# Starting the first group's row-max pass earlier: stack 0 loads moved ahead of the last batch's stores, four score banks for the first group, and the waits reworked to match

A Trainium2 kernel in raw Bass, reviewed for correctness before it was run.

## The reference

~~~python
import numpy as np
import jax
import jax.numpy as jnp
def _softmax(x, axis=-1):
    return jax.nn.softmax(x, axis=axis)
def _gelu(x):
    return jax.nn.gelu(x, approximate=True)
def _silu(x):
    return jax.nn.silu(x)
def _sigmoid(x):
    return jax.nn.sigmoid(x)
def _layernorm(x, axis=-1, eps=1e-05):
    m = jnp.mean(x, axis=axis, keepdims=True)
    v = jnp.var(x, axis=axis, keepdims=True)
    return (x - m) / jnp.sqrt(v + eps)
def _scatter_add(tgt, idx, src, axis=0):
    return tgt.at[idx].add(src)
def _segment_sum(src, seg, n):
    return jax.ops.segment_sum(src, seg, n)
kernel_name = 'mk_adaln_d1_jaxref_r4_08ee38'
def setup_inputs(seed: int=0):
    np.random.seed(seed)
    _w = jnp.asarray
    def _L0_attn_setup():
        import jax, jax.numpy as jnp
        import numpy as np
        B, T, E, H = (1, 512, 256, 16)
        HD = E // H
        key = jax.random.key(seed)
        ks = jax.random.split(key, 8)
        s = 0.02
        mk = lambda k, sh: jax.random.normal(k, sh, jnp.float32) * s
        return {'x': jax.random.normal(ks[0], (B, T, E), jnp.float32), 'wq': mk(ks[1], (E, E)), 'bq': jnp.zeros((E,), jnp.float32), 'wk': mk(ks[2], (E, E)), 'bk': jnp.zeros((E,), jnp.float32), 'wv': mk(ks[3], (E, E)), 'bv': jnp.zeros((E,), jnp.float32), 'wg': mk(ks[4], (E, E)), 'bg': jnp.zeros((E,), jnp.float32), 'wo': mk(ks[5], (E, E)), 'bo': jnp.zeros((E,), jnp.float32), 'wd': mk(ks[6], (H, E)), 'bd': jnp.zeros((H,), jnp.float32), 'gamma': jnp.ones((E,), jnp.float32), 'beta': jnp.zeros((E,), jnp.float32)}
    _L0_attn_in = _L0_attn_setup()
    def _L0_ffn_setup():
        import jax, jax.numpy as jnp
        import numpy as np
        D, H, O, E, TOPK = (256, 1024, 256, 8, 2)
        B, S = (4, 256)
        key = jax.random.key(seed)
        ks = jax.random.split(key, 12)
        std = 0.02
        return {'hidden_states': jax.random.normal(ks[0], (B, S, D), dtype=jnp.float32), 'norm_weight': jnp.ones((D,), dtype=jnp.float32), 'router_w': jax.random.normal(ks[1], (E, D), dtype=jnp.float32) * std, 'sw1': jax.random.normal(ks[2], (D, H), dtype=jnp.float32) * (1.0 / np.sqrt(D)), 'sb1': jnp.zeros((H,), dtype=jnp.float32), 'sw2': jax.random.normal(ks[3], (H, O), dtype=jnp.float32) * (1.0 / np.sqrt(H)), 'sb2': jnp.zeros((O,), dtype=jnp.float32), 'ew1': jax.random.normal(ks[4], (E, D, H), dtype=jnp.float32) * (1.0 / np.sqrt(D)), 'eb1': jnp.zeros((E, H), dtype=jnp.float32), 'ew2': jax.random.normal(ks[5], (E, H, O), dtype=jnp.float32) * (1.0 / np.sqrt(H)), 'eb2': jnp.zeros((E, O), dtype=jnp.float32)}
    _L0_ffn_in = _L0_ffn_setup()
    _L0_c = _w((lambda *s: np.random.randn(*s).astype(np.float32) * 0.05)(4, 256))
    _L0_wmod = _w((lambda *s: np.random.randn(*s).astype(np.float32) * 0.05)(256, 6 * 256) * 256 ** (-0.5))
    _d = {'L0_attn_x': _L0_attn_in['x'], 'L0_attn_wq': _L0_attn_in['wq'], 'L0_attn_bq': _L0_attn_in['bq'], 'L0_attn_wk': _L0_attn_in['wk'], 'L0_attn_bk': _L0_attn_in['bk'], 'L0_attn_wv': _L0_attn_in['wv'], 'L0_attn_bv': _L0_attn_in['bv'], 'L0_attn_wg': _L0_attn_in['wg'], 'L0_attn_bg': _L0_attn_in['bg'], 'L0_attn_wo': _L0_attn_in['wo'], 'L0_attn_bo': _L0_attn_in['bo'], 'L0_attn_wd': _L0_attn_in['wd'], 'L0_attn_bd': _L0_attn_in['bd'], 'L0_attn_gamma': _L0_attn_in['gamma'], 'L0_attn_beta': _L0_attn_in['beta'], 'L0_ffn_norm_weight': _L0_ffn_in['norm_weight'], 'L0_ffn_router_w': _L0_ffn_in['router_w'], 'L0_ffn_sw1': _L0_ffn_in['sw1'], 'L0_ffn_sb1': _L0_ffn_in['sb1'], 'L0_ffn_sw2': _L0_ffn_in['sw2'], 'L0_ffn_sb2': _L0_ffn_in['sb2'], 'L0_ffn_ew1': _L0_ffn_in['ew1'], 'L0_ffn_eb1': _L0_ffn_in['eb1'], 'L0_ffn_ew2': _L0_ffn_in['ew2'], 'L0_ffn_eb2': _L0_ffn_in['eb2'], 'L0_c': _L0_c, 'L0_wmod': _L0_wmod}
    _x0 = _d['L0_attn_x']
    _d['L0_attn_x'] = jax.random.normal(jax.random.fold_in(jax.random.key(seed), 1), (4, 1024, 256), dtype=_x0.dtype)
    del _x0
    return _d
def reference(L0_attn_x, L0_attn_wq, L0_attn_bq, L0_attn_wk, L0_attn_bk, L0_attn_wv, L0_attn_bv, L0_attn_wg, L0_attn_bg, L0_attn_wo, L0_attn_bo, L0_attn_wd, L0_attn_bd, L0_attn_gamma, L0_attn_beta, L0_ffn_norm_weight, L0_ffn_router_w, L0_ffn_sw1, L0_ffn_sb1, L0_ffn_sw2, L0_ffn_sb2, L0_ffn_ew1, L0_ffn_eb1, L0_ffn_ew2, L0_ffn_eb2, L0_c, L0_wmod):
    def _L0_attn_ref(x, wq, bq, wk, bk, wv, bv, wg, bg, wo, bo, wd, bd, gamma, beta):
        import jax, jax.numpy as jnp
        import numpy as np
        B, T, E, H = (1, 512, 256, 16)
        HD = E // H
        Bx, Tx, Ex = x.shape
        scale = jnp.sqrt(jnp.asarray(HD, jnp.float32))
        def proj(w, b):
            return (x @ w.T + b).reshape(Bx, Tx, H, HD).transpose(0, 2, 1, 3)
        Q, K, V = (proj(wq, bq), proj(wk, bk), proj(wv, bv))
        inv_freq = 1.0 / 10000.0 ** (jnp.arange(0, HD, 2, dtype=jnp.float32) / HD)
        freqs = jnp.arange(Tx, dtype=jnp.float32)[:, None] * inv_freq[None, :]
        emb = jnp.concatenate([freqs, freqs], axis=-1)
        cos, sin = (jnp.cos(emb), jnp.sin(emb))
        def rope(t):
            x1, x2 = (t[..., ::2], t[..., 1::2])
            t_rot = jnp.stack([-x2, x1], axis=-1).reshape(t.shape)
            return t * cos + t_rot * sin
        Q, K = (rope(Q), rope(K))
        scores = jnp.einsum('bhqd,bhkd->bhqk', Q, K) / scale
        pd = jax.nn.sigmoid(x.mean(axis=1) @ wd.T + bd)
        log_decay = jnp.log(1.0 - jnp.exp2(-5.0 - 8.0 * pd))
        idx = jnp.arange(Tx)
        pos_diff = jnp.clip(idx[None, :] - idx[:, None], 0, None).astype(jnp.float32)
        scores = scores + pos_diff[None, None] * log_decay[:, :, None, None]
        attn = jax.nn.softmax(scores, axis=-1)
        out = jnp.einsum('bhqk,bhkd->bhqd', attn, V).transpose(0, 2, 1, 3).reshape(Bx, Tx, Ex)
        og = out.reshape(Bx, Tx, H, HD)
        mu = og.mean(axis=(1, 3), keepdims=True)
        var = ((og - mu) ** 2).mean(axis=(1, 3), keepdims=True)
        on = ((og - mu) / jnp.sqrt(var + 1e-05)).reshape(Bx, Tx, Ex) * gamma + beta
        gate = jax.nn.silu(x @ wg.T + bg)
        return gate * on @ wo.T + bo
    def _L0_ffn_ref(hidden_states, norm_weight, router_w, sw1, sb1, sw2, sb2, ew1, eb1, ew2, eb2):
        import jax, jax.numpy as jnp
        import numpy as np
        D, H, O, E, TOPK = (256, 1024, 256, 8, 2)
        B, S = (4, 256)
        b, s, d = hidden_states.shape
        var = jnp.mean(jnp.square(hidden_states), axis=-1, keepdims=True)
        normed = hidden_states * jax.lax.rsqrt(var + 1e-08) * norm_weight
        shared = jnp.maximum(normed @ sw1 + sb1, 0.0) @ sw2 + sb2
        flat = normed.reshape(-1, d)
        T = flat.shape[0]
        probs = jax.nn.sigmoid(flat @ router_w.T)
        scores, idx = jax.lax.top_k(probs, TOPK)
        w = scores / (jnp.sum(scores, axis=-1, keepdims=True) + 1e-06)
        comb = jnp.zeros((T, E), dtype=flat.dtype)
        comb = comb.at[jnp.arange(T)[:, None], idx].add(w)
        h = jnp.maximum(jnp.einsum('td,edh->teh', flat, ew1) + eb1[None, :, :], 0.0)
        eo = jnp.einsum('teh,eho->teo', h, ew2) + eb2[None, :, :]
        routed = jnp.einsum('teo,te->to', eo, comb)
        return shared + routed.reshape(b, s, -1)
    x = L0_attn_x
    mod = (_silu(L0_c) @ L0_wmod).reshape(L0_c.shape[0], 6, 1, -1)
    sa, ca, ga, sb, cb, gb = (mod[:, 0], mod[:, 1], mod[:, 2], mod[:, 3], mod[:, 4], mod[:, 5])
    ga = (2 * (ga >= 0) - 1) * jnp.maximum(jnp.abs(ga), 0.25)
    gb = (2 * (gb >= 0) - 1) * jnp.maximum(jnp.abs(gb), 0.25)
    h = _layernorm(x, axis=-1) * (1 + ca) + sa
    x = x + ga * _L0_attn_ref(h, L0_attn_wq, L0_attn_bq, L0_attn_wk, L0_attn_bk, L0_attn_wv, L0_attn_bv, L0_attn_wg, L0_attn_bg, L0_attn_wo, L0_attn_bo, L0_attn_wd, L0_attn_bd, L0_attn_gamma, L0_attn_beta)
    h = _layernorm(x, axis=-1) * (1 + cb) + sb
    x = x + gb * _L0_ffn_ref(h, L0_ffn_norm_weight, L0_ffn_router_w, L0_ffn_sw1, L0_ffn_sb1, L0_ffn_sw2, L0_ffn_sb2, L0_ffn_ew1, L0_ffn_eb1, L0_ffn_ew2, L0_ffn_eb2)
    return x
_drawn_inputs = setup_inputs
def setup_inputs(seed=0):
    import zlib
    import numpy as np
    out = dict(_drawn_inputs(seed))
    spreads = {'L0_attn_bq': (0.0, 0.8),
     'L0_attn_bk': (0.0, 0.8),
     'L0_attn_bv': (0.0, 0.296),
     'L0_attn_bg': (0.0, 0.761),
     'L0_attn_bo': (0.0, 0.1),
     'L0_attn_bd': (0.0, 0.8),
     'L0_attn_gamma': (1.0, 0.6),
     'L0_attn_beta': (0.0, 0.8),
     'L0_ffn_norm_weight': (1.0, 0.2),
     'L0_ffn_sb1': (0.0, 0.464),
     'L0_ffn_sb2': (0.0, 0.307),
     'L0_ffn_eb1': (0.0, 0.67),
     'L0_ffn_eb2': (0.0, 0.471)}
    factors = {'L0_attn_wq': 8.0,
     'L0_attn_wk': 8.0,
     'L0_attn_wv': 8.0,
     'L0_attn_wg': 2.878,
     'L0_attn_wo': 2.724,
     'L0_attn_wd': 47.741}
    for name, (base, spread) in spreads.items():
        noise = np.random.default_rng([zlib.crc32(name.encode()), seed]).standard_normal(out[name].shape)
        drawn = base * np.exp(spread * noise) if base else spread * noise
        out[name] = jnp.asarray(drawn.astype(out[name].dtype))
    for name, factor in factors.items():
        out[name] = (out[name] * factor).astype(out[name].dtype)
    return out
~~~

## The kernel before

This version passed the check below.

Parts that the change does not touch are left out, as marked.

~~~python
from contextlib import ExitStack
import numpy as np
import concourse.bass as bass
from concourse import mybir
F32 = mybir.dt.float32
BF16 = mybir.dt.bfloat16
I32 = mybir.dt.int32
U32 = mybir.dt.uint32
ALU = mybir.AluOpType
ACT = mybir.ActivationFunctionType
AX = mybir.AxisListType
P = 128
B, T, E = 4, 1024, 256
H = 16
HD = E // H
NT = B * T // P
TB = T // P
KC = E // P
NE = 8
HID = 1024
HC = HID // P
GH = 4
HG = H // GH
NG = B * HG
QH = T // 512
LN2 = float(np.log(2.0))
Q_PART = [0, 0, 1, 1, 0, 2]
K_PART = [0, 1, 0, 1, 2, 0]
ROWS_QK = 16 * len(Q_PART)
ROW_M = ROWS_QK
ROWS_NEAR = ROWS_QK + 1
N_EXT = 9
ROWS_FAR = ROWS_NEAR + N_EXT
STEPS = 2 * QH * TB
BLOCKS = STEPS // 2
NMAX = GH * TB * 2
MSEQ = NMAX + 1
PRING = 8
PLACES = 4 * BLOCKS - 5
OPEN = 1
SLOTS = 2 * B * T + NE * P
NTILE = SLOTS // P
def constants():
# ... lines 44 to 59 left out
    eidx = np.broadcast_to(np.tile(np.arange(NE) - NE, NT).astype(f), (P, NT * NE)).copy()
# ... lines 61 to 67 left out
ORDER = [0, 1, 2, 3, 16] + list(range(4, 16))
PROJECTED = {j: n + 1 for n, j in enumerate(ORDER)}
# ... lines 70 to 84 left out
def build(nc, a, out, dbg=None, upto=99):
    ctx = ExitStack()
    with ctx:
        def sb(name, shape, dt=F32):
            return ctx.enter_context(nc.sbuf_tensor(name, shape, dt))
        def sem(name):
            return ctx.enter_context(nc.semaphore(name))
        def dram(name, shape, dt=F32):
            return nc.dram_tensor(name, shape, dt).ap() if not dbg else nc.dram_tensor(name, shape, dt, kind="ExternalOutput").ap()
        qkS = dram("qkS", [B, 2, 3, E, T], BF16)
        qeS = dram("qeS", [B, N_EXT, H, T], BF16)
        vS = dram("vS", [B, P, TB, H * 32])
        gS = dram("gS", [B, E, T])
        oS = dram("oS", [B, E, T])
        ldS = dram("ldS", [B, H, TB])
        sS = dram("sS", [B, H, T])
        rS = dram("rS", [B, H, T])
        nS = dram("nS", [B * T, E])
        yS = dram("yS", [2 * B * T + SLOTS, E])
        bank = [ctx.enter_context(nc.psum_tensor(f"bank{i}", [P, 512], F32)) for i in range(4, 8)]
        score_ps = [ctx.enter_context(nc.psum_tensor(f"score{i}", [P, 2, 512], F32)) for i in range(2)]
        low = [score_ps[0][:, 0, :], score_ps[0][:, 1, :], score_ps[1][:, 0, :], score_ps[1][:, 1, :]]
        hib = [t[:, :] for t in bank]
        max_ps = hib[0:2]
        out_ps = hib[2:4]
        X = sb("X", [P, NT, E])
        W = sb("W", [P, NE, 2, 2048])
        ident = sb("ident", [P, P])
        ones = sb("ones", [P, P])
        relu_t = sb("relu_t", [P, P])
        head_avg = sb("head_avg", [P, P])
        wT = sb("wT", [P, 5, KC, E])
        rows = sb("rows", [P, 4, B, E])
        modT = sb("modT", [P, 4, B])
        smallT = sb("smallT", [P, 56 + NE * HC])
        fcol = sb("fcol", [P, 12])
        bv_row = sb("bv_row", [P, E])
        bo_row = sb("bo_row", [P, E])
        mv1 = sb("mv1", [P, NT, 2])
        rst1 = sb("rst1", [P, NT])
        st6 = sb("st6", [P, NT, 6])
        tmpA = sb("tmpA", [P, NT])
        tmpB = sb("tmpB", [P, NT])
        LDb = sb("LDb", [P, B * H])
        def region(e, k, n, dt=F32):
            ap = W[:, :, :, :].rearrange("p e w x -> p (e w x)")[:, e * 4096 + k:e * 4096 + k + n]
            return ap if dt == F32 else ap.bitcast(dt)
        stackQ = [region(4 + i, 0, 2048, BF16).rearrange("p (h t) -> p h t", h=GH) for i in range(4)]
        stackK = [region(4 + i, 2048, 2048, BF16).rearrange("p (h t) -> p h t", h=GH) for i in range(4)]
        ctx1 = ExitStack()
        if True:
            with ctx1:
                def sb1(name, shape, dt=F32):
                    return ctx1.enter_context(nc.sbuf_tensor(name, shape, dt))
# ... lines 139 to 150 left out
        OT = region(4, 0, 2048).rearrange("p (c t) -> p c t", c=KC)
        GT = region(4, 2048, 2048).rearrange("p (c t) -> p c t", c=KC)
        RB = region(5, 0, 2048).rearrange("p (c t) -> p c t", c=KC)
# ... lines 154 to 156 left out
        HT = region(7, 0, 4096).rearrange("p (c t) -> p c t", c=HC)
        GT2 = OT
        U = wT[:, 0:2, :, :].rearrange("p w c e -> p w (c e)")
# ... lines 160 to 174 left out
        LG = sb("LG", [P, NT, NE])
# ... lines 176 to 203 left out
        CUM = region(4, 2304, 256).rearrange("p (e t) -> p e t", e=NE)
# ... lines 205 to 221 left out
        TC = 8
# ... lines 223 to 226 left out
        QF, RF = (region(4, 2960 + 64 * i, 64).rearrange("p (k t) -> p k t", k=2) for i in range(2))
        POSI, QI, RI = (region(4, 3088 + 64 * i, 64, I32).rearrange("p (k t) -> p k t", k=2) for i in range(3))
# ... lines 229 to 231 left out
        WG = mv1[:, :, :].rearrange("p t k -> p k t")
        ET = sb("ET", [P, 80], I32)
        TIX = st_words[:, 0:NTILE].bitcast(I32)
        DIX = st_words[:, NTILE:2 * NTILE].bitcast(I32)
        GI = sb("GI", [P, 4], I32)
        DI = sb("DI", [P, 4], I32)
# ... lines 238 to 242 left out
        XT = [misc[:, 2 + i, :].rearrange("p (c t) -> p c t", c=KC) for i in range(2)]
# ... lines 244 to 264 left out
        s_qkev = sem("qk_copied")
        s_vev = sem("v_copied")
        s_gate = sem("gate_made")
        s_cosm = sem("rope_cos_part")
# ... lines 269 to 271 left out
        s_p2 = sem("part2")
        s_p3 = sem("part3")
        s_pout = sem("parts_stored")
        s_gout = sem("gate_stored")
        s_vout = sem("v_stored")
        s_mean = sem("h_mean")
        s_z16 = sem("decay_logit")
        s_zb = sem("decay_z")
        s_e16 = sem("decay_exp")
        s_pd = sem("decay_pd")
        s_ld = sem("log_decay")
        s_qe = sem("decay_rows")
        s_qeo = sem("decay_rows_stored")
        s_ldo = sem("log_decay_stored")
        s_ldb = sem("log_decay_loaded")
        s_kx = sem("key_rows_loaded")
        s_stk = [sem(f"stack_loaded{i}") for i in range(4)]
        s_vld = [sem(f"v_loaded{i}") for i in range(2)]
        s_mm = sem("max_scores")
        s_mx = sem("max_taken")
        s_mc = sem("max_combined")
        s_mrow = sem("max_row_placed")
        s_s = sem("scores_made")
        s_exp = sem("exp_done")
        s_dect = sem("decay_tables")
        s_dec = sem("decay_applied")
        s_pv = sem("pv_done")
        s_oev = sem("out_copied")
        s_od = [sem(f"out_stored{i}") for i in range(2)]
        s_sums = sem("sums_loaded")
        s_inv = sem("sums_inverted")
# ... lines 303 to 360 left out
        N_W, N_CST = 10, 15
# ... lines 362 to 373 left out
        def _(sp):
            for opened in (s_ldo, s_pout, s_gout, s_vout, s_qeo, s_od[0], s_od[1], s_mrow):
                sp.nop().then_inc(opened, OPEN)
            def first(dst, src):
                sp.dma_start(dst, src).then_inc(s_w, 16)
            def cst(dst, src):
                sp.dma_start(dst, src, allow_slow_non_contiguous=True).then_inc(s_cst, 16)
            def load_x(b):
                sp.dma_start(X[:, TB * b:TB * b + TB, :], a["L0_attn_x"][b].rearrange("(t p) e -> p t e", p=P)).then_inc(s_x[b], 16)
# ... lines 383 to 392 left out
            for i, w in enumerate(("bq", "bk", "bg", "gamma", "beta")):
                col = (0, 2, 4, 8, 10)[i]
                cst(fcol[:, col:col + KC], a["L0_attn_" + w].rearrange("(c p) -> p c", p=P))
            cst(cosT, a["c_cos"])
            cst(sinT, a["c_sin"])
            cst(bv_row[:, :], a["L0_attn_bv"].unsqueeze(0).broadcast_to([P, E]))
            cst(bd16[:, :], a["L0_attn_bd"].unsqueeze(1))
            cst(eight, a["c_eight"])
            cst(qrow, a["c_qrow"])
            cst(bo_row[:, :], a["L0_attn_bo"].unsqueeze(0).broadcast_to([P, E]))
            cst(relu_t[:, :], a["c_relu"])
            cst(head_avg[:, :], a["c_head"])
            cst(sb1c[:, :], a["L0_ffn_sb1"].rearrange("(c p) -> p c", p=P))
            load_x(2)
            load_x(3)
            with sp.Fori(0, B) as b:
                for c in range(4):
                    w, oc = c // 2, c % 2
                    sp.wait_ge(s_p3, OPEN + 4 * b + c + 1)
                    sp.dma_start(qkS[bass.ds(b, 1), w, :, P * oc:P * oc + P, :].rearrange("o k p t -> p (o k) t"),
                                 pb[:, c, :, :]).then_inc(s_pout, 16)
                sp.wait_ge(s_gate, OPEN + 4 * b + 4)
                for oc in range(KC):
                    sp.dma_start(gS[bass.ds(b, 1), P * oc:P * oc + P, :].rearrange("o p t -> p (o t)"),
                                 gz[:, 2 * oc:2 * oc + 2, :].rearrange("p n t -> p (n t)")).then_inc(s_gout, 16)
                sp.wait_ge(s_vev, OPEN + 4 * b + 4)
                sp.dma_start(vS[bass.ds(b, 1), :, :, :].rearrange("o p t c -> p (o t) c"),
                             Vx.rearrange("p t h c -> p t (h c)")).then_inc(s_vout, 16)
                sp.wait_ge(s_ld, b + 1)
                sp.dma_start(ldS[bass.ds(b, 1), :, :].rearrange("o h q -> (h q) o"), lt[:, 8:9]).then_inc(s_ldo, 16)
                sp.wait_ge(s_qe, OPEN + b + 1)
                for r0, r1, src in ((0, 3, 0), (3, 6, 0), (6, 9, 3)):
                    sp.dma_start(qeS[bass.ds(b, 1), r0:r1, :, :].rearrange("o r h (q x) -> (h q) (o r) x", x=P),
                                 qeb[:, src:src + 3, :]).then_inc(s_qeo, 16)
            sp.wait_ge(s_ldo, OPEN + 16 * B)
            sp.dma_start(LDb[:, :], ldS.rearrange("b h q -> (b h) q")[:, 0:1].rearrange("x o -> o x").broadcast_to([P, B * H]), allow_slow_non_contiguous=True).then_inc(s_ldb, 16)
            sp.wait_ge(s_pout, OPEN + 64 * B)
            sp.wait_ge(s_gout, OPEN + 32 * B)
            sp.wait_ge(s_vout, OPEN + 16 * B)
            sp.wait_ge(s_qeo, OPEN + 48 * B)
            for i in range(4):
                for h in range(GH):
                    sp.dma_start(stackK[i][ROW_M:ROWS_FAR, h, :], a["c_kext"].bitcast(BF16)).then_inc(s_kx, 16)
            def load_stack(b, hg):
                for j in range(6):
                    for w, part, st in ((0, Q_PART[j], stackQ[hg]), (1, K_PART[j], stackK[hg])):
                        src = qkS[bass.ds(b, 1), w, part, 64 * hg:64 * hg + 64, :].rearrange("o (h d) t -> d (o h) t", d=HD)
                        sp.dma_start(st[16 * j:16 * j + 16, :, :], src).then_inc(s_stk[hg], 16)
                sp.dma_start(stackQ[hg][ROWS_NEAR:ROWS_FAR, :, :],
                             qeS[bass.ds(b, 1), :, GH * hg:GH * hg + GH, :].rearrange("o r h t -> r (o h) t")).then_inc(s_stk[hg], 16)
            def load_v(b, hg):
                sp.dma_start(Vst[hg % 2], vS[bass.ds(b, 1), :, :, P * hg:P * hg + P].rearrange("o p t c -> p (o t) c")).then_inc(s_vld[hg % 2], 16)
            def place_max(g):
                sp.wait_ge(s_mx, MSEQ * (g + 1) + 2)
                st = stackQ[place_max.hg]
                sp.dma_start(st[ROW_M:ROW_M + 1, :, :].rearrange("o h (q t) -> o (h q) t", t=P), mrow[:, :]).then_inc(s_mrow, 16)
            def store_out(b, hg, qh):
                g = base_of(b) + hg
                sp.wait_ge(s_oev, 2 * g + qh + 3)
                for i in range(GH):
                    f0 = (GH * hg + i) * HD
                    sp.dma_start(sS[bass.ds(b, 1), GH * hg + i, 512 * qh:512 * qh + 512],
                                 Os[qh][32 * i + HD:32 * i + HD + 1, :]).then_inc(s_od[qh], 16)
                    sp.dma_start(oS[bass.ds(b, 1), f0:f0 + HD, 512 * qh:512 * qh + 512].rearrange("o p t -> p (o t)"),
                                 Os[qh][32 * i:32 * i + HD, :]).then_inc(s_od[qh], 16)
            def slot(b, hg, last):
                g = base_of(b) + hg
                nxt = hg + 2
                if not last or nxt < HG:
                    if nxt >= 4:
                        load_stack(b + 1, nxt - 4)
                    else:
                        load_stack(b, nxt)
                if not last or hg + 1 < HG:
                    if hg + 1 == HG:
                        load_v(b + 1, 0)
                    else:
                        load_v(b, hg + 1)
                store_out(b, hg, 0)
                if not last or hg + 1 < HG:
                    place_max.hg = (hg + 1) % HG
                    place_max(g + 1)
                store_out(b, hg, 1)
            load_stack(0, 0)
            load_v(0, 0)
            load_stack(0, 1)
            place_max.hg = 0
            place_max(0)
            def load_sums(b0, b1):
                sp.dma_start(sums[:, b0:b1, :], sS[b0:b1, :, :].rearrange("b h (q x) -> (h q) b x", x=P)).then_inc(s_sums, 16)
            def store_inverses(b0, b1, count):
                sp.dma_start(rS[b0:b1, :, :].rearrange("b h (q x) -> (h q) b x", x=P), sums[:, b0:b1, :]).then_inc(s_ro, 16)
                sp.wait_ge(s_ro, count)
            def load3(b):
                sp.dma_start(OT, oS[bass.ds(b, 1), :, :].rearrange("o (c p) t -> p (o c) t", p=P)).then_inc(s_ot, 16)
                for h in range(H):
                    sp.dma_start(RB[HD * (h % 8):HD * (h % 8) + HD, h // 8, :],
                                 rS[bass.ds(b, 1), h, :].broadcast_to([HD, T])).then_inc(s_rb, 16)
                sp.dma_start(GT, gS[bass.ds(b, 1), :, :].rearrange("o (c p) t -> p (o c) t", p=P)).then_inc(s_ot, 16)
            def guarded(b, last):
                for hg in range(HG):
                    g = base_of(b) + hg
                    sp.wait_ge(s_pv, BLOCKS * g + 4)
                    if last and hg == 2:
                        for qh in range(QH):
                            sp.wait_ge(s_od[qh], OPEN + 128 * (NG - 2))
                        load_sums(0, B - 1)
                    if last and hg == 3:
                        sp.wait_ge(s_inv, 1)
                        store_inverses(0, B - 1, 16)
                        load3(0)
                        sp.dma_start(sw1, a["L0_ffn_sw1"].rearrange("(c p) h -> p c h", p=P)).then_inc(s_sw, 16)
                        sp.dma_start(sw2, a["L0_ffn_sw2"].rearrange("(c p) e -> p c e", p=P)).then_inc(s_sw, 16)
                        sp.dma_start(sb2_row, a["L0_ffn_sb2"].unsqueeze(0).broadcast_to([P, E])).then_inc(s_sw, 16)
                        sp.dma_start(nw_row, a["L0_ffn_norm_weight"].unsqueeze(0).broadcast_to([P, E])).then_inc(s_sw, 16)
                    slot(b, hg, last)
            with sp.Fori(0, B - 1) as b:
# ... lines 510 to 541 left out
            sp.dma_start(eb2r.rearrange("p e o -> p (e o)"),
                         a["L0_ffn_eb2"].rearrange("e o -> (e o)").unsqueeze(0).broadcast_to([P, NE * E])).then_inc(s_eb2, 16)
            sp.wait_ge(s_tix, 1)
            sp.wait_ge(s_nst, 16 * B)
# ... lines 546 to 564 left out
        def _(pool):
# ... lines 566 to 571 left out
            POOL_CH = 6
            with pool.Fori(0, B) as b:
# ... lines 574 to 584 left out
                pool.wait_ge(s_ld, b + 1)
                pool.wait_ge(s_qeo, apart(pool, OPEN + 48 * b))
                chain.apart(g.tensor_scalar(qc, qrow, lt[:, 9:10], None, ALU.mult))
                chain(g.tensor_copy(qeb[:, 3, :], qc))
# ... lines 589 to 593 left out
            def pool_slot(b, hg):
                gr = base_of(b) + hg
                done = 0
                for s in range(STEPS):
                    qh, kt, hp = s // 16, s % 16 // 2, s % 2
                    if kt // 4 == qh:
                        if s == 0:
                            pool.wait_ge(s_dect, GH * (gr + 1))
                        pool.wait_ge(s_exp, STEPS * gr + s + 3)
                        j = kt % 4
# ... lines 604 to 608 left out
            def pool3(b):
# ... lines 610 to 614 left out
                xb = X[:, bass.ds(b * TB, TB), :]
                g.tensor_tensor(xb, xb, gabo.unsqueeze(1).broadcast_to([P, TB, E]), ALU.add).then_inc(s_xbo, 1)
                pool.wait_ge(s_h2, b + 1)
                chain.apart(g.tensor_tensor(gbsb, rows[:, 3, bb, :].rearrange("p o e -> p (o e)"), sb2_row, ALU.mult))
                g.tensor_tensor(xb, xb, gbsb.unsqueeze(1).broadcast_to([P, TB, E]), ALU.add).then_inc(s_xsb, 1)
            POOL3 = B * POOL_CH
            pool.wait_ge(s_sw, 64)
# ... lines 622 to 625 left out
            def stage_indices(dst, src, tile, count):
                g.tensor_copy(dst[:, :], src[:, bass.ds(tile, 4)]).then_inc(s_gi, 1)
                pool.wait_ge(s_gi, apart(pool, count) if not isinstance(count, int) else count)
            def gather(u):
                g.indirect_dma_start(out=Xg[u % 2], out_offset=None, in_=nS[:, :],
# ... lines 631 to 666 left out
        def _(act):
# ... lines 668 to 672 left out
            for n in range(8):
                b, half = n // 2, n % 2
                act.wait_ge(s_mod, n + 2)
                s.copy(rows[:, 2 * half:2 * half + 2, b, :], low[n % 4].rearrange("p (k e) -> p k e", k=2)).then_inc(s_rowc, 1)
            act.wait_ge(s_cst, 16 * N_CST)
            with act.Fori(0, B) as b:
# ... lines 679 to 689 left out
                def part1(c):
                    act.wait_ge(s_rr, OPEN + 4 * b + c + 1)
                    if c == 0:
                        act.wait_ge(s_pout, OPEN + 64 * b)
                    s.copy(pb[:, c, 0, :], rope_r[:, c % 2, :]).then_inc(s_p1, 1)
                def part2(c):
                    act.wait_ge(s_r1, 4 * b + c + 1)
                    s.copy(pb[:, c, 1, :], rope_r[:, c % 2, :]).then_inc(s_p2, 1)
                for j in range(8):
# ... lines 699 to 704 left out
                    s.activation(qs[:, c, 512 * half:512 * half + 512], hib[j % 4], ACT.Identity,
                                 bias=fcol[:, 2 * w + oc:2 * w + oc + 1], scale=0.25 if w == 0 else 1.0).then_inc(s_qkev, 1)
                    if j == 5:
                        part1(0)
# ... lines 709 to 715 left out
                for j in range(8, 12):
                    act.wait_ge(s_proj, OPEN + 17 * b + PROJECTED[j])
                    if j == 8:
                        act.wait_ge(s_gout, OPEN + 32 * b)
                    oc = (j - 8) // 2
                    s.activation(gz[:, j - 8, :], hib[j % 4], ACT.Silu, bias=fcol[:, 4 + oc:5 + oc]).then_inc(s_gate, 1)
# ... lines 722 to 725 left out
                part2(3)
            act.wait_ge(s_ldb, 16)
            act.wait_ge(s_pout, OPEN + 64 * B)
            act.wait_ge(s_qeo, OPEN + 48 * B)
            act.wait_ge(s_vout, OPEN + 16 * B)
            act.wait_ge(s_proj, OPEN + 17 * B)
            def out_copy(gr, qh):
# ... lines 733 to 735 left out
            def act_slot(b, hg):
                gr = base_of(b) + hg
                for i in range(GH):
                    hcol = b * H + (GH * hg + i)
                    s.activation(Dec[hg % 2][:, i, :], relu_t[:, :], ACT.Exp, scale=LDb[:, bass.ds(hcol, 1)]).then_inc(s_dect, 1)
                for st in range(STEPS):
                    act.wait_ge(s_s, STEPS * gr + st + 1)
# ... lines 743 to 764 left out
            def act3b(b):
                for n in range(4):
                    act.wait_ge(s_ntr, 4 * b + n + 1)
                    half, fc = n // 2, n % 2
                    s.copy(NTr[:, fc, 512 * half:512 * half + 512], low[n]).then_inc(s_nT, 1)
            act3b(0)
            with act.Fori(1, B) as b:
# ... lines 772 to 810 left out
        def _(dve):
# ... lines 812 to 815 left out
            for i in range(5):
                dve.wait_ge(s_wtr, i + 1)
                v.tensor_copy(wT[:, i, :, :].rearrange("p c e -> p (c e)"), (low + hib)[i]).then_inc(s_wev, 1)
            dve.wait_ge(s_wtr, 6)
            v.tensor_copy(smallT[:, :], hib[1][:, 0:56 + NE * HC]).then_inc(s_wev, 1)
# ... lines 821 to 867 left out
            def batch(b, base, last):
# ... lines 869 to 888 left out
                for c in range(4):
# ... lines 890 to 901 left out
                    if c == 0:
                        dve.wait_ge(s_proj, OPEN + 17 * b + PROJECTED[16])
                        dve.wait_ge(s_ldo, OPEN + 16 * b)
                        dve.wait_ge(s_qe, OPEN + b)
                        v.tensor_copy(lt[:, 0:1], low[0][:, 0:1]).then_inc(s_zb, 1)
                    if c == 1:
                        dve.wait_ge(s_e16, 2 * b + 1)
# ... lines 909 to 912 left out
                for n in range(4):
                    dve.wait_ge(s_proj, OPEN + 17 * b + PROJECTED[12 + n])
                    if n == 0:
                        dve.wait_ge(s_vout, OPEN + 16 * b)
                    for k in range(2):
                        ins = v.tensor_tensor(Vx[:, 2 * n + k, :, 0:HD], hib[n][:, E * k:E * k + E].rearrange("p (h d) -> p h d", h=H),
                                              bv_row[:, :].rearrange("p (h d) -> p h d", h=H), ALU.add)
                    ins.then_inc(s_vev, 1)
                rest2(2)
                rest2(3)
            per1 = 1 + 8 + 1 + 3 + 5 + 2 + 3
            normalise(0)
            base1 = chain.n
            batch(0, base1, False)
            assert chain.n == per1
            statistics(2)
            statistics(3)
            base2 = chain.base + chain.n - per1
            with dve.Fori(1, B - 1) as b:
                batch(b, base2 + b * per1, False)
            batch(B - 1, base2 + (B - 1) * per1, True)
            def take_max(gr, x):
                dve.wait_ge(s_mm, MSEQ * gr + x + 1)
                if x == 0:
                    dve.wait_ge(s_mc, OPEN + gr)
                v.tensor_reduce(mp[:, x:x + 1], max_ps[x % 2], AX.X, ALU.max).then_inc(s_mx, 1)
            def combine(gr):
                dve.wait_ge(s_mx, MSEQ * gr + NMAX + 2)
                v.tensor_reduce(mc[:, :], mp[:, :].rearrange("p (x k) -> p x k", k=2), AX.X, ALU.max).then_inc(s_mc, 1)
                dve.wait_ge(s_mm, MSEQ * (gr + 1))
                dve.wait_ge(s_mrow, OPEN + 16 * gr)
                v.tensor_scalar(mrow[:, :], max_ps[0][0:NMAX // 2, 0:P], -1.0, None, ALU.mult).then_inc(s_mx, 1)
            dve.nop().then_inc(s_mx, 2)
            for x in range(NMAX):
                take_max(0, x)
            combine(0)
            def dve_slot(b, hg, last):
                gr = base_of(b) + hg
                if not last or hg + 1 < HG:
                    for x in range(NMAX):
                        take_max(gr + 1, x)
                    combine(gr + 1)
            with dve.Fori(0, B - 1) as b:
                for hg in range(HG):
                    dve_slot(b, hg, False)
            for hg in range(HG):
                dve_slot(B - 1, hg, True)
            def invert(b0, b1, count):
                dve.wait_ge(s_sums, count)
# ... lines 962 to 996 left out
            def tail(b):
# ... lines 998 to 1000 left out
                for n in range(4):
                    dve.wait_ge(s_wo, 4 * b + n + 1)
                    u = U[:, n % 2, :].rearrange("p (t e) -> p t e", t=2)
                    v.tensor_tensor(u, low[n][:, :].rearrange("p (t e) -> p t e", t=2),
                                    rows[:, 0, bass.ds(b, 1), :].broadcast_to([P, 2, E]), ALU.mult).then_inc(s_woev, 1)
                    dve.wait_ge(s_woev, 4 * b + n + 1)
                    xx = X[:, bass.ds(b * TB + 2 * n, 2), :]
# ... lines 1008 to 1045 left out
            def dve_shared(b, n0, n1):
                dve.wait_ge(s_xsb, b + 1)
                for n in range(n0, n1):
                    dve.wait_ge(s_g2, OPEN + 4 * b + n + 1)
                    u = U[:, n % 2, :].rearrange("p (t e) -> p t e", t=2)
                    v.tensor_tensor(u, hib[2 + n % 2].rearrange("p (t e) -> p t e", t=2),
                                    rows[:, 3, bass.ds(b, 1), :].broadcast_to([P, 2, E]), ALU.mult).then_inc(s_g2m, 1)
                    dve.wait_ge(s_g2m, OPEN + 4 * b + n + 1)
                    xx = X[:, bass.ds(b * TB + 2 * n, 2), :]
# ... lines 1055 to 1058 left out
            RSQRT = 2 + 3 * 3
            FRONT_A, FRONT_B, TAIL = 4, 3 + RSQRT + 3 + 1, 3 + 3 + 1 + RSQRT + 2 + 1 + 3 + RSQRT
# ... lines 1061 to 1138 left out
            def slot_marks(c):
# ... lines 1140 to 1147 left out
                c5(v.tensor_scalar(ob[:, :, 0, :], ob[:, :, 1, :], part[:, 0:1], None, ALU.mult))
                v.tensor_tensor(ob[:, :, 1, :], ob[:, :, 1, :], place[:, k, t0:t0 + TC].unsqueeze(2).broadcast_to([P, TC, NTILE]), ALU.mult).then_inc(s_ob, 1)
            dve.wait_ge(s_nst, 16 * B)
            dve.wait_ge(s_ntr, 4 * B)
# ... lines 1152 to 1168 left out
            def hidden(i, u):
                for half in range(2):
                    dve.wait_ge(s_u2, 2 * i + half + 1)
                    if half == 0 and not (isinstance(i, int) and i < 2):
                        dve.wait_ge(s_htr, i - 1)
                    v.tensor_copy(Hn[u % 2][:, 512 * half:512 * half + 512], low[half]).then_inc(s_hn, 1)
            def result(i, it, u, e):
                dve.wait_ge(s_d, i + 1)
# ... lines 1177 to 1195 left out
            with dve.Fori(0, B // 2) as ib:
                for j in range(2):
# ... lines 1198 to 1202 left out
                    dve.wait_ge(s_c6, 4 * ib + 2 * j + 1)
                    v.tensor_tensor(y1, y1, rows[:, 3, bass.ds(2 * ib + j, 1), :].broadcast_to([P, TB, E]), ALU.mult).then_inc(s_c6, 1)
                    dve.wait_ge(s_c6, 4 * ib + 2 * j + 2)
                    xx = X[:, bass.ds(2 * TB * ib + TB * j, TB), :]
                    v.tensor_tensor(xx, xx, y1, ALU.add).then_inc(s_fin, 1)
        @block.tensor
        def _(pe):
# ... lines 1210 to 1241 left out
            def project(b, j):
# ... lines 1243 to 1247 left out
                elif j < 16:
                    for k in range(2):
                        tt = 2 * (j - 12) + k
                        for c in range(KC):
                            ins = t.matmul(dst[:, E * k:E * k + E], hT[:, c, P * tt:P * tt + P], wT[:, 2, c, :], start=c == 0, stop=c == KC - 1)
                else:
                    for c in range(KC):
                        ins = t.matmul(low[0][:, 0:1], wdr[:, c, :, :].rearrange("p h q -> p (h q)"), mean2[:, c:c + 1], start=c == 0, stop=False)
                    ins = t.matmul(low[0][:, 0:1], eight, bd16[:, :], start=False, stop=True)
                ins.then_inc(s_proj, 1)
            with pe.Fori(0, B) as b:
                for half in range(2):
                    for fc in range(KC):
                        n = 2 * half + fc
                        for k in range(4):
                            tt = 4 * half + k
                            pe.wait_ge(s_xh, TB * b + tt + 1)
                            if n == 0 and k == 0:
                                pe.wait_ge(s_hT, OPEN + 4 * b)
                                pe.wait_ge(s_zb, OPEN + b)
                            ins = t.transpose(low[n][:, P * k:P * k + P], xh[:, tt, P * fc:P * fc + P], ident[:, :])
                        ins.then_inc(s_tr, 1)
                for j in ORDER:
                    if j == 0:
                        pe.wait_ge(s_hT, OPEN + 4 * b + 4)
                        pe.wait_ge(s_vev, OPEN + 4 * b)
                    elif 4 <= j < 12:
                        pe.wait_ge(s_qkev, 8 * b + j - 3)
                    elif 12 <= j < 16:
                        pe.wait_ge(s_gate, OPEN + 4 * b + j - 11)
                    elif j == 16:
                        pe.wait_ge(s_mean, OPEN + b + 1)
                    project(b, j)
            pe.wait_ge(s_hT, OPEN + 4 * B)
            pe.wait_ge(s_vev, OPEN + 4 * B)
            pe.wait_ge(s_zb, OPEN + B)
            pe.wait_ge(s_kx, 16 * 16)
            pe.nop().then_inc(s_pv, 4)
            def max_scores(gr, hg, x, uses):
                h, qt, kh = x // 16, x % 16 // 2, x % 2
                if x == 0:
                    pe.wait_ge(s_stk[hg], 16 * 13 * uses)
                    pe.wait_ge(s_mx, MSEQ * gr + 2)
                else:
                    pe.wait_ge(s_mx, MSEQ * gr + x + 1)
                t.matmul(max_ps[x % 2], stackQ[hg][0:ROWS_QK, h, P * qt:P * qt + P],
                         stackK[hg][0:ROWS_QK, h, 512 * kh:512 * kh + 512], start=True, stop=True).then_inc(s_mm, 1)
            def max_turn(gr):
                pe.wait_ge(s_mc, OPEN + gr + 1)
                t.transpose(max_ps[0][0:NMAX // 2, 0:P], mc[:, :], ident[:, :]).then_inc(s_mm, 1)
            def scores(gr, hg, st):
                qh, kt, hp = st // 16, st % 16 // 2, st % 2
                far = P * min(max(kt - 4 * qh, 0), 4)
                pe.wait_ge(s_exp, STEPS * gr + st + 1)
                for k in range(2):
                    h = 2 * hp + k
                    key = slice(P * kt, P * kt + P)
                    for c0, c1, rws in ((0, far, ROWS_FAR), (far, 512, ROWS_NEAR)):
                        if c1 > c0:
                            ins = t.matmul(score_ps[st % 2][:, k, c0:c1], stackK[hg][0:rws, h, key],
                                           stackQ[hg][0:rws, h, 512 * qh + c0:512 * qh + c1], start=True, stop=True)
                ins.then_inc(s_s, 1)
            def weigh(gr, hg, blk):
# ... lines 1311 to 1313 left out
                if kt // 4 == qh:
                    pe.wait_ge(s_dec, OPEN + 16 * gr + (2 * kt + 2 if qh == 0 else 8 + 2 * (kt - 4) + 2))
                else:
                    pe.wait_ge(s_exp, STEPS * gr + 2 * blk + 4)
                for i in range(GH):
                    ins = t.matmul(out_ps[qh][32 * i:32 * i + 32, :], Vst[hg % 2][:, kt, 32 * i:32 * i + 32],
                                   Pb[(2 * blk + i // 2) % PRING][:, i % 2, :], start=kt == 0, stop=kt == TB - 1,
                                   tile_position=(0, 32 * i))
                ins.then_inc(s_pv, 1)
            def head_stats(b):
                pe.wait_ge(s_fst, b + 1)
                t.matmul(hib[0][:, 0:4], head_avg[:, :], mvf[:, :, :].rearrange("p c k -> p (c k)"), start=True, stop=True).then_inc(s_gmm, 1)
            def pe_slot(b, hg, last):
                gr = base_of(b) + hg
                nxt = not last or hg + 1 < HG
                nhg = (hg + 1) % HG
                uses = b + 1 if hg + 1 < HG else b + 2
                pe.wait_ge(s_mrow, OPEN + 16 * (gr + 1))
                pe.wait_ge(s_vld[hg % 2], 16 * (2 * b + hg // 2 + 1))
                done = [0]
                def max_here(place):
                    while nxt and done[0] < max_items(place):
                        max_scores(gr + 1, nhg, done[0], uses)
                        done[0] += 1
                for blk in range(BLOCKS):
                    max_here(4 * blk)
                    scores(gr, hg, 2 * blk)
                    max_here(4 * blk + 1)
                    if nxt and blk == BLOCKS - 1:
                        max_turn(gr + 1)
                    if not nxt and blk == BLOCKS - 4:
                        pe.wait_ge(s_mx, MSEQ * NG + 2)
                        head_stats(0)
                    scores(gr, hg, 2 * blk + 1)
                    max_here(4 * blk + 2)
                    max_here(4 * blk + 3)
                    if blk:
                        weigh(gr, hg, blk - 1)
                weigh(gr, hg, BLOCKS - 1)
            for x in range(NMAX):
                max_scores(0, 0, x, 1)
            max_turn(0)
            with pe.Fori(0, B - 1) as b:
                for hg in range(HG):
                    pe_slot(b, hg, False)
            for hg in range(HG):
                pe_slot(B - 1, hg, True)
            def pe3(b):
                pe.wait_ge(s_gt, b + 1)
                for n in range(4):
                    if n == 0:
                        pe.wait_ge(s_nT, 4 * b)
                    for k in range(2):
                        tt = 2 * n + k
                        for c in range(KC):
                            ins = t.matmul(low[n][:, E * k:E * k + E], OT[:, c, P * tt:P * tt + P], wT[:, 4, c, :], start=c == 0, stop=c == KC - 1)
                    ins.then_inc(s_wo, 1)
            def pe_shared(b, between=lambda place: None):
                pe.wait_ge(s_sw, 64)
                pe.wait_ge(s_gst, b + 2 if not isinstance(b, int) else B)
                for half in range(2):
                    for hc in range(HC):
                        n = HC * half + hc
                        if n >= 2:
                            pe.wait_ge(s_relu, OPEN + 16 * b + n - 1)
                        else:
                            pe.wait_ge(s_relu, OPEN + 16 * b)
                        for c in range(KC):
# ... lines 1382 to 1426 left out
            def counts():
# ... lines 1428 to 1430 left out
                t.matmul(low[0][:, 0:NT * NE], before, mm, start=True, stop=True)
                t.matmul(low[1][:, 0:NT * NE], ones[:, :], mm, start=True, stop=True).then_inc(s_pe4, 1)
            def slot_table(c):
                pe.wait_ge(s_ob, c + 1)
# ... lines 1435 to 1444 left out
            def x_turn(i, it, u):
                pe.wait_ge(s_gx[u % 2], 32 * it + (16 if u % 4 < 2 else 32))
                if not (isinstance(i, int) and i < 2):
                    pe.wait_ge(s_xT, i - 1)
# ... lines 1449 to 1510 left out
def kernel(**inputs):
# ... lines 1512 to 1516 left out
    handles = {name: nc.dram_tensor(f"in_{name}_dram", x.shape, mybir.dt.from_np(x.dtype), kind="ExternalInput").ap()
               for name, x in given.items()}
    out = nc.dram_tensor("out_0_dram", (B, T, E), F32, kind="ExternalOutput").ap()
# ... lines 1520 to 1523 left out
~~~

## The change

The first head group's row-max pass needs only batch 0's projections, so its stack and key rows are loaded before the last batch's stores, and the tensor engine no longer waits for all four stacks or the V copies before starting. That first group has the score banks to itself, so it rotates over the four `low` banks instead of the two `max_ps` banks, letting matmuls run further ahead of the reductions. One wait formula written in terms of `len(banks)` serves both rotations. The key-row semaphore is split per stack, and the remaining waits move to just before the work that needs them.

~~~diff
--- before.py
+++ after.py
@@ -106,8 +106,9 @@
         low = [score_ps[0][:, 0, :], score_ps[0][:, 1, :], score_ps[1][:, 0, :], score_ps[1][:, 1, :]]
         hib = [t[:, :] for t in bank]
         max_ps = hib[0:2]
         out_ps = hib[2:4]
+        first_max = low
         X = sb("X", [P, NT, E])
         W = sb("W", [P, NE, 2, 2048])
         ident = sb("ident", [P, P])
         ones = sb("ones", [P, P])
@@ -283,9 +284,9 @@
         s_qe = sem("decay_rows")
         s_qeo = sem("decay_rows_stored")
         s_ldo = sem("log_decay_stored")
         s_ldb = sem("log_decay_loaded")
-        s_kx = sem("key_rows_loaded")
+        s_kx = [sem(f"key_rows_loaded{i}") for i in range(4)]
         s_stk = [sem(f"stack_loaded{i}") for i in range(4)]
         s_vld = [sem(f"v_loaded{i}") for i in range(2)]
         s_mm = sem("max_scores")
         s_mx = sem("max_taken")
@@ -404,9 +405,9 @@
             cst(head_avg[:, :], a["c_head"])
             cst(sb1c[:, :], a["L0_ffn_sb1"].rearrange("(c p) -> p c", p=P))
             load_x(2)
             load_x(3)
-            with sp.Fori(0, B) as b:
+            def store1(b):
                 for c in range(4):
                     w, oc = c // 2, c % 2
                     sp.wait_ge(s_p3, OPEN + 4 * b + c + 1)
                     sp.dma_start(qkS[bass.ds(b, 1), w, :, P * oc:P * oc + P, :].rearrange("o k p t -> p (o k) t"),
@@ -423,24 +424,33 @@
                 sp.wait_ge(s_qe, OPEN + b + 1)
                 for r0, r1, src in ((0, 3, 0), (3, 6, 0), (6, 9, 3)):
                     sp.dma_start(qeS[bass.ds(b, 1), r0:r1, :, :].rearrange("o r h (q x) -> (h q) (o r) x", x=P),
                                  qeb[:, src:src + 3, :]).then_inc(s_qeo, 16)
-            sp.wait_ge(s_ldo, OPEN + 16 * B)
-            sp.dma_start(LDb[:, :], ldS.rearrange("b h q -> (b h) q")[:, 0:1].rearrange("x o -> o x").broadcast_to([P, B * H]), allow_slow_non_contiguous=True).then_inc(s_ldb, 16)
-            sp.wait_ge(s_pout, OPEN + 64 * B)
-            sp.wait_ge(s_gout, OPEN + 32 * B)
-            sp.wait_ge(s_vout, OPEN + 16 * B)
-            sp.wait_ge(s_qeo, OPEN + 48 * B)
-            for i in range(4):
+            def load_key_rows(i):
                 for h in range(GH):
-                    sp.dma_start(stackK[i][ROW_M:ROWS_FAR, h, :], a["c_kext"].bitcast(BF16)).then_inc(s_kx, 16)
+                    sp.dma_start(stackK[i][ROW_M:ROWS_FAR, h, :], a["c_kext"].bitcast(BF16)).then_inc(s_kx[i], 16)
             def load_stack(b, hg):
                 for j in range(6):
                     for w, part, st in ((0, Q_PART[j], stackQ[hg]), (1, K_PART[j], stackK[hg])):
                         src = qkS[bass.ds(b, 1), w, part, 64 * hg:64 * hg + 64, :].rearrange("o (h d) t -> d (o h) t", d=HD)
                         sp.dma_start(st[16 * j:16 * j + 16, :, :], src).then_inc(s_stk[hg], 16)
                 sp.dma_start(stackQ[hg][ROWS_NEAR:ROWS_FAR, :, :],
                              qeS[bass.ds(b, 1), :, GH * hg:GH * hg + GH, :].rearrange("o r h t -> r (o h) t")).then_inc(s_stk[hg], 16)
+            with sp.Fori(0, B - 1) as b:
+                store1(b)
+            sp.wait_ge(s_pout, OPEN + 64 * (B - 1))
+            sp.wait_ge(s_qeo, OPEN + 48 * (B - 1))
+            load_key_rows(0)
+            load_stack(0, 0)
+            store1(B - 1)
+            sp.wait_ge(s_ldo, OPEN + 16 * B)
+            sp.dma_start(LDb[:, :], ldS.rearrange("b h q -> (b h) q")[:, 0:1].rearrange("x o -> o x").broadcast_to([P, B * H]), allow_slow_non_contiguous=True).then_inc(s_ldb, 16)
+            sp.wait_ge(s_pout, OPEN + 64 * B)
+            sp.wait_ge(s_gout, OPEN + 32 * B)
+            sp.wait_ge(s_vout, OPEN + 16 * B)
+            sp.wait_ge(s_qeo, OPEN + 48 * B)
+            for i in range(1, 4):
+                load_key_rows(i)
             def load_v(b, hg):
                 sp.dma_start(Vst[hg % 2], vS[bass.ds(b, 1), :, :, P * hg:P * hg + P].rearrange("o p t c -> p (o t) c")).then_inc(s_vld[hg % 2], 16)
             def place_max(g):
                 sp.wait_ge(s_mx, MSEQ * (g + 1) + 2)
@@ -472,9 +482,8 @@
                 if not last or hg + 1 < HG:
                     place_max.hg = (hg + 1) % HG
                     place_max(g + 1)
                 store_out(b, hg, 1)
-            load_stack(0, 0)
             load_v(0, 0)
             load_stack(0, 1)
             place_max.hg = 0
             place_max(0)
@@ -934,9 +943,10 @@
             def take_max(gr, x):
                 dve.wait_ge(s_mm, MSEQ * gr + x + 1)
                 if x == 0:
                     dve.wait_ge(s_mc, OPEN + gr)
-                v.tensor_reduce(mp[:, x:x + 1], max_ps[x % 2], AX.X, ALU.max).then_inc(s_mx, 1)
+                banks = first_max if isinstance(gr, int) and gr == 0 else max_ps
+                v.tensor_reduce(mp[:, x:x + 1], banks[x % len(banks)], AX.X, ALU.max).then_inc(s_mx, 1)
             def combine(gr):
                 dve.wait_ge(s_mx, MSEQ * gr + NMAX + 2)
                 v.tensor_reduce(mc[:, :], mp[:, :].rearrange("p (x k) -> p x k", k=2), AX.X, ALU.max).then_inc(s_mc, 1)
                 dve.wait_ge(s_mm, MSEQ * (gr + 1))
@@ -1278,20 +1288,18 @@
                     elif j == 16:
                         pe.wait_ge(s_mean, OPEN + b + 1)
                     project(b, j)
             pe.wait_ge(s_hT, OPEN + 4 * B)
-            pe.wait_ge(s_vev, OPEN + 4 * B)
             pe.wait_ge(s_zb, OPEN + B)
-            pe.wait_ge(s_kx, 16 * 16)
+            pe.wait_ge(s_kx[0], 16 * GH)
             pe.nop().then_inc(s_pv, 4)
             def max_scores(gr, hg, x, uses):
                 h, qt, kh = x // 16, x % 16 // 2, x % 2
+                banks = first_max if isinstance(gr, int) and gr == 0 else max_ps
                 if x == 0:
                     pe.wait_ge(s_stk[hg], 16 * 13 * uses)
-                    pe.wait_ge(s_mx, MSEQ * gr + 2)
-                else:
-                    pe.wait_ge(s_mx, MSEQ * gr + x + 1)
-                t.matmul(max_ps[x % 2], stackQ[hg][0:ROWS_QK, h, P * qt:P * qt + P],
+                pe.wait_ge(s_mx, MSEQ * gr + 2 + max(x - len(banks), -1))
+                t.matmul(banks[x % len(banks)], stackQ[hg][0:ROWS_QK, h, P * qt:P * qt + P],
                          stackK[hg][0:ROWS_QK, h, 512 * kh:512 * kh + 512], start=True, stop=True).then_inc(s_mm, 1)
             def max_turn(gr):
                 pe.wait_ge(s_mc, OPEN + gr + 1)
                 t.transpose(max_ps[0][0:NMAX // 2, 0:P], mc[:, :], ident[:, :]).then_inc(s_mm, 1)
@@ -1351,9 +1359,12 @@
                         weigh(gr, hg, blk - 1)
                 weigh(gr, hg, BLOCKS - 1)
             for x in range(NMAX):
                 max_scores(0, 0, x, 1)
+            pe.wait_ge(s_vev, OPEN + 4 * B)
             max_turn(0)
+            for i in range(1, 4):
+                pe.wait_ge(s_kx[i], 16 * GH)
             with pe.Fori(0, B - 1) as b:
                 for hg in range(HG):
                     pe_slot(b, hg, False)
             for hg in range(HG):
~~~

## The check

The check is the build for the chip, then a run in the instruction-level simulator with its race detector on. The run must end, and the outputs must be finite and agree with the reference within bounds. The ways it can end:

A. it passes
B. a data race: two accesses to the same memory (SBUF, PSUM or DRAM) that nothing orders, a PSUM bank conflict among them
C. a semaphore race: a wait that different increments can meet, or an increment or clear that is not ordered with a wait and can change what the wait sees
D. deadlock or hang: instructions wait on each other for ever, whether the build finds the cycle, the simulator stops, or the run times out
E. NaN or inf turns up in an output or on the way
F. wrong values: finite, but they differ from the reference by more than the check allows
G. a read of memory that was never written or still holds another tile's data, or an access out of bounds
H. the build refuses the kernel: no space, an operand or instruction that the hardware rules do not allow, or a check of the builder such as low-precision accumulation
I. the chip stops the program with an error

## The review, before the run

**Max banks and `s_mx` (least trusted).** PE writes `banks[x % len(banks)]` and DVE reduces the same bank in `take_max`. Only `s_mx` tells PE that a bank is free again.

- DVE opens the semaphore with `dve.nop().then_inc(s_mx, 2)`. Each group adds 64 reductions and one `mrow` write, so `MSEQ` is 65.
- After `take_max(gr, i)` the value is `MSEQ*gr + 3 + i`. Two other waits agree with this: `combine` waits for `MSEQ*gr + NMAX + 2`, and `place_max` waits for `MSEQ*(g+1) + 2`.
- Item x overwrites item x − L, where L is the bank count. It therefore needs `MSEQ*gr + 3 + x - L`. With L = 2 that is `MSEQ*gr + x + 1`, exactly the old wait.
- The new line is `pe.wait_ge(s_mx, MSEQ * gr + 2 + max(x - len(banks), -1))`, which is one lower.

First group, L = 4:
- x = 4 writes `low[0]` and waits for 2, which the opening nop already supplies. The reduction of item 0 from `low[0]` only brings the value to 3.
- x = 5 waits for 3, which covers item 0, but it writes `low[1]`, which item 1 needs.
- Every later item is short in the same way.

Later groups, L = 2:
- x = 2 waits for `MSEQ*gr + 2` and needs `MSEQ*gr + 3`.
- x = 0 is also one lower than before, but `pe_slot` first waits on `s_mrow`, which follows the `mrow` read.

No other edge runs from DVE back to PE inside a group: `s_mm` goes from PE to DVE, and `s_mc` comes only at the end. Timing does not hide the gap. By the Trainium skill's VectorE page, a 512-element fp32 reduction from PSUM costs about (120 + 512)/0.96, or 660 ns. Its TensorE page puts a 512-column bf16 matmul nearer 215 ns. PE therefore runs up against this wait, and the wait releases it onto the bank DVE is reading or is about to read. The Trainium skill's PSUM page says a TensorE write against a VectorE read in one bank and quadrant is a collision and is not arbitrated.

**Hand-over of `low`.** Its phase-1 uses are the transposes, closed by `s_hT`, and the decay logit, closed by `s_zb`. Both waits remain. The first `scores` into `score_ps` follows `s_mrow >= OPEN + 16`, after every first-group reduction. Safe.

**`hib` banks.** `s_vev` now sits after the first 64 matmuls and before `max_turn(0)`, the first new write to `hib`. `out_ps` is used later still. Safe.

**DRAM order.** `load_stack(0, 0)` reads batch 0 of `qkS` and `qeS`. SP first waits for `OPEN + 64*(B-1)` and `OPEN + 48*(B-1)`, before batch 3's stores are issued. All three earlier batches are therefore complete. Safe.

**Counts.**
- `s_kx[i]` gets 4 × 16 and is waited at `16 * GH` = 64.
- `s_stk[0]` still gets 13 × 16 per use; only its place in the program changed.
- The key rows of stacks 1 to 3 are waited for before the slots.
- SP needs nothing from PE's max pass before `store1(B - 1)`, so there is no cycle.

**Bank choice.** `isinstance(gr, int) and gr == 0` is used on both engines. Loop expressions and the last batch's nonzero integers both take `max_ps`. They agree.

**SBUF reuse.** Stack 0 occupies region 4 while batch 3 still runs. `mp` can now be written before batch 3's stores finish. The phase-1 layout is not shown, so aliasing there stays open; if present it would be another unordered access.

**Numerics and shapes.** Operands and the reduction are unchanged. Each `low` entry is one 512-column fp32 bank. Nothing new is read unwritten.

Chances: A 4%, B 88%, C 2%, D 1%, E 1%, F 2%, G 1%, H 1%, I 0%.

Forecast: B

## The result

The version failed with a data race.

~~~text
PsumBankConflict: PSUM bank conflict (core 0): DVE READ(score0) and the earlier PE WRITE(score0) both use PSUM bank 4, partitions 0-31, and nothing orders them: the earlier instruction is PE instruction #292 and engine DVE is only synchronized with PE instructions through #288. Two engines may not access one 2048-byte PSUM bank within the same 32-partition quadrant at the same time, reads included and whether or not their bytes overlap (here partitions 0-127 on PE and 0-127 on DVE): the bank is one single-ported RAM per partition and the hardware does not arbitrate. On trn2 the NEFF runs to completion and NRT reports TRAINIUM_NC_ERROR_TYPE_PSUM_COLLISION (NRT_EXEC_COMPLETED_WITH_ERR, code 1004), a colliding read can return corrupted data and a colliding Activation or DVE write is mostly dropped; measured for every pairing of a PE write, an Activation read or write and a DVE read or write in one block, clean across quadrants and across banks. Order the two with a semaphore wait, or put them on different banks. (neuron-cc's scheduler fences such pairs, in a pass concourse does not run; Tile serializes the accesses to each PSUM bank.)
Prior Instruction I-8611 :  PE Matmult wait:S[max_taken]>=2 out=[dt.float32@score0_set:[[1024, 128], [1, 512]]] in=[dt.bfloat16@W_set+36864:[[65536, 96], [1, 512]], dt.bfloat16@W_set+33024:[[65536, 96], [1, 128]]] start_tensor_calc=True stop_tensor_calc=True tile_size=(128, 128) tile_position=(0, 0)  update:S[max_scores]++1
Current Instruction I-4985 : DVE TensorReduce wait:S[max_combined]>=1 out=[dt.float32@mp_set:[[64, 128], [1, 1]]] in=[dt.float32@score0_set:[[1024, 128], [1, 512]]] op=AluOpType.max axis=AxisListType.X  update:S[max_taken]++1
~~~

## The repair

A later version passed the same check. Against the failing version:

~~~diff
--- before.py
+++ after.py
@@ -1291,19 +1291,19 @@
             pe.wait_ge(s_hT, OPEN + 4 * B)
             pe.wait_ge(s_zb, OPEN + B)
             pe.wait_ge(s_kx[0], 16 * GH)
             pe.nop().then_inc(s_pv, 4)
             def max_scores(gr, hg, x, uses):
                 h, qt, kh = x // 16, x % 16 // 2, x % 2
                 banks = first_max if isinstance(gr, int) and gr == 0 else max_ps
                 if x == 0:
                     pe.wait_ge(s_stk[hg], 16 * 13 * uses)
-                pe.wait_ge(s_mx, MSEQ * gr + 2 + max(x - len(banks), -1))
+                pe.wait_ge(s_mx, MSEQ * gr + 2 + max(x - len(banks) + 1, 0))
                 t.matmul(banks[x % len(banks)], stackQ[hg][0:ROWS_QK, h, P * qt:P * qt + P],
                          stackK[hg][0:ROWS_QK, h, 512 * kh:512 * kh + 512], start=True, stop=True).then_inc(s_mm, 1)
             def max_turn(gr):
                 pe.wait_ge(s_mc, OPEN + gr + 1)
                 t.transpose(max_ps[0][0:NMAX // 2, 0:P], mc[:, :], ident[:, :]).then_inc(s_mm, 1)
             def scores(gr, hg, st):
                 qh, kt, hp = st // 16, st % 16 // 2, st % 2
                 far = P * min(max(kt - 4 * qh, 0), 4)
                 pe.wait_ge(s_exp, STEPS * gr + st + 1)
~~~

## Why

**The fault.** The tensor engine's wait in `max_scores` is one too low for reusing a bank:

`pe.wait_ge(s_mx, MSEQ * gr + 2 + max(x - len(banks), -1))`

The vector engine opens `s_mx` with `dve.nop().then_inc(s_mx, 2)`, and each `take_max` adds one. After the reduction of item i in group gr, the value is `MSEQ*gr + 3 + i`. Item x overwrites the bank of item x − L, with L = `len(banks)`, so it must wait for `MSEQ*gr + 3 + x - L`. The line waits for one less.

**How the message arises.** In the first group L is 4.

- Items 0 to 3 wait for 2 + (−1) = 1, and each uses a fresh bank.
- Item 4 waits for 2 + 0 = 2, and `banks[4 % 4]` is `low[0]` again. The opening nop alone meets that wait.

The printed matmul carries `wait:S[max_taken]>=2` and writes `score0_set`, the tensor behind `low[0]`. In the first group only item 4 waits for 2, since item 5 waits for 3. The printed reduction carries `wait:S[max_combined]>=1`, which is the x == 0 wait `OPEN + gr` with gr = 0, so it is item 0's reduction.

That reduction also waits for `s_mm` to reach 1, which covers item 0's matmul only. The numbers agree: the vector engine is synchronized through PE #288, and the conflicting matmul is #292, four later. The write of item 4 came before the read of item 0 in the same bank, and neither waits for the other.

**The repair.** It changes this one line to `max(x - len(banks) + 1, 0)`.

- With L = 4, items 0 to 3 wait for 2. Item 4 waits for 3, so item 0's reduction must be done.
- With L = 2 the line gives `MSEQ*gr + 2` at x = 0 and `MSEQ*gr + x + 1` afterwards, exactly the two waits of the first version.

This is a cure and not a silenced check, because the missing edge from the read back to the next write now exists. The floor of 0 instead of −1 matters less: items that reuse no bank of their own group are covered by other orderings.

**Not part of the fault.** The four-bank rotation, the split `s_kx`, the earlier `load_stack(0, 0)`, `store1` and the moved `s_vev` wait all stay in the version that passed.

**Not settled.** By arithmetic the later groups were short too: item 2 with L = 2 would wait for `MSEQ*gr + 2` where `MSEQ*gr + 3` was needed. The run stopped before reaching them, so that is not run. Nothing shows whether the outputs would have been wrong.

## On a chip

It can do harm on a chip: by the tool message, when the two accesses of such a pair meet in the bank on trn2, the collision error with code 1004 is reported, and a colliding read can return corrupted data. By the code, a matmul with `start=True` that lands before the reduction also replaces item 0's scores, so that reduction would take the maximum of item 4's scores.

## The review in hindsight

The review was right, down to the item. The deciding step was to write the semaphore's value after reduction i as `MSEQ*gr + 3 + i`, confirm it against the waits in `combine` and `place_max`, and derive what item x needs when it overwrites item x − L. Checking the formula against the old wait at L = 2 showed it to be one low. Evaluating x = 4 at L = 4 then gave a wait of 2 that "the opening nop already supplies". The run stopped on exactly that matmul and item 0's reduction.

The timing estimate was not needed, since the missing edge alone settles the case. The doubt left open under SBUF reuse is answered as far as the check goes: the repaired version keeps that reordering and passed.

## What to carry to other kernels

When a wait is rewritten for a ring of a different depth, write down the semaphore's value after each release and evaluate the new formula at the first item that reuses a buffer. Put the old depth through it as well: wherever it gives a lower wait than the old one, find the other ordering that covers the difference, or treat it as a fault. Remember an opening increment in that count, because here it met the first reuse wait before any buffer had been released. In PSUM, a matmul that reuses a bank needs an edge back from the engine that reads it, as well as the forward edge to that reader.
